# A change to a kernel

A Trainium2 kernel in raw Bass. Each change is traced through the code before it is run; then its result is given, and at the end why.

## The inputs

The reference program's inputs, by name, type and shape:

~~~text
x: float32 [8, 256, 128]
cond_8: float32 [8, 8]
L0_cond_W_base: float32 [128, 128]
L0_cond_b_base: float32 [128]
L0_cond_As: float32 [8, 16, 128]
L0_cond_Bs: float32 [8, 128, 16]
L0_ffn_ln_w: float32 [128]
L0_ffn_Wg: float32 [128, 8]
L0_ffn_bg: float32 [8]
L0_ffn_W1a: float32 [8, 128, 512]
L0_ffn_b1a: float32 [8, 512]
L0_ffn_W1b: float32 [8, 128, 512]
L0_ffn_b1b: float32 [8, 512]
L0_ffn_W2: float32 [8, 512, 128]
L0_ffn_b2: float32 [8, 128]
L1_cond_weight: float32 [8, 128, 128]
L1_cond_mask: float32 [128, 128]
L1_cond_bias: float32 [128]
L1_ffn_ln1_w: float32 [2, 128]
L1_ffn_ln1_b: float32 [2, 128]
L1_ffn_ln2_w: float32 [2, 128]
L1_ffn_ln2_b: float32 [2, 128]
L1_ffn_wq: float32 [2, 128, 128]
L1_ffn_wk: float32 [2, 128, 128]
L1_ffn_wv: float32 [2, 128, 128]
L1_ffn_wo: float32 [2, 128, 128]
L1_ffn_bq: float32 [2, 128]
L1_ffn_bk: float32 [2, 128]
L1_ffn_bv: float32 [2, 128]
L1_ffn_bo: float32 [2, 128]
L1_ffn_gate_w: float32 [2, 128, 8]
L1_ffn_gate_b: float32 [2, 8]
L1_ffn_e_w1: float32 [2, 8, 128, 512]
L1_ffn_e_b1: float32 [2, 8, 512]
L1_ffn_e_w2: float32 [2, 8, 512, 128]
L1_ffn_e_b2: float32 [2, 8, 128]
~~~

## The kernel

This version passes the check below. Parts that the changes do not touch are left out, as marked.

~~~python
from contextlib import ExitStack
import numpy as np
import concourse.bass as bass
from concourse import mybir
F32 = mybir.dt.float32
F32R = mybir.dt.float32r
BF16 = mybir.dt.bfloat16
U32 = mybir.dt.uint32
ALU = mybir.AluOpType
ACT = mybir.ActivationFunctionType
AX = mybir.AxisListType
B, S, D = 8, 256, 128
P = 128
N = B * S
NT = N // P
TPB = S // P
BLK = 512
NBLK = N // BLK
TB = BLK // P
E = 8
F = 512
FC = F // P
EC = NBLK * FC
CH = E * EC
H, HD = 16, 8
L = 2
HG = 4
NG = H // HG
SLOT = 32
LORA_SCALE = 2.0
RMS_EPS = float(np.finfo(np.float32).eps)
LN_EPS = 1e-5
ATT_SCALE = HD ** -0.5
NEG = -1e30
PARTS = 3
ROW_OF = [0, 3 * HD, 5 * HD]
MROW = 6 * HD
MROWS = 2
RING = 3
QK_LOADS = 2 * 6 + 1
SUNITS = 12
T_FREE = 3
S_FREE = 2
PROB_FREE = 2
OT_FREE = 2
BANK_FREE = 1
GEL_FREE = 4
U_FREE = 4
ACT_FREE = 4
U32_FREE = 4
def lay(items):
    table, at = {}, 0
    for name, n in items:
        table[name] = (at, at + n)
        at += n
    return table, at
COL, NCOL = lay([("ln_w", 1), ("ln1_w", L), ("ln1_b", L), ("ln2_w", L), ("ln2_b", L), ("bq", L), ("bk", L),
                 ("b1a", E * FC), ("b1b", E * FC), ("e_b1", E * FC)])
ROW, NROW = lay([("b_base", D), ("bias", D), ("bg", E), ("gate_b0", E), ("gate_b1", E), ("bv0", D), ("bv1", D),
                 ("bo0", D), ("bo1", D), ("cond", B * E), ("iota", E)])
class Signals:
    def __init__(self, sem, tag, names):
        self.all = {n: sem(f"{tag}_{n}") for n in names.split()}
    def __getattr__(self, name):
        return self.all[name]
def build(nc, xT, As, BsT, WbT, w_er, cols_in, rows_in, Wg, W1a, W1b, W2, b2, WT, maskT,
          att_in, e_w1, e_w2, e_b1s, out):
    we_dram = [nc.dram_tensor(f"we_dram{m}", [E, N], F32, kind="Internal").ap() for m in range(2)]
    qk_dram = nc.dram_tensor("qk_dram", [PARTS, 2, HD, H * S], BF16, kind="Internal").ap()
    ids_dram = nc.dram_tensor("ids_dram", [B, 2], U32, kind="Internal").ap()
    with ExitStack() as ctx:
        def sb(name, shape, dt=F32):
            return ctx.enter_context(nc.sbuf_tensor(name, shape, dt))
        def sem(name):
            return ctx.enter_context(nc.semaphore(name))
        bank = [ctx.enter_context(nc.psum_tensor(f"bank{i}", [P, BLK], F32)) for i in range(8)]
# ... lines 77 to 80 left out
        hT_hi = sb("hT_hi", [P, N], F32R)
        hT_lo = sb("hT_lo", [P, N], F32R)
        cols = sb("cols", [P, NCOL])
        rows = sb("rows", [P, NROW])
        ident = sb("ident", [P, P])
        ident_bf = sb("ident_bf", [P, P], BF16)
        mask_q = sb("mask_q", [P, 2 * P], BF16)
        mask_k = sb("mask_k", [P, 2 * P], BF16)
        weff = sb("weff", [P, B, D])
        stat = sb("stat", [P, NT, 6])
        mv = sb("mv", [P, NT, 2])
        var = sb("var", [P, NT])
        rstd = sb("rstd", [P, NT])
        half = sb("half", [P, NT])
# ... lines 95 to 110 left out
        qp = sb("qp", [P, RING, H * S], BF16)
        kp = sb("kp", [P, RING, H * S], BF16)
# ... lines 113 to 134 left out
        (prob, vaug, oT, qk32, qkr, qks, zn, zT, onorm, onT, orec, mmax, msp) = views([
            ([2, 3 * BLK], F32), ([RING, TPB, H, SLOT], F32), ([NG, S], F32), ([2, S], F32), ([2, S], F32),
            ([PARTS, 2, S], BF16), ([TPB, D], F32), ([S], F32), ([TPB, D], F32), ([S], F32), ([TPB, H], F32),
            ([TPB, H], F32), ([TPB, MROWS, H], BF16)])
# ... lines 139 to 148 left out
        def oseq_at(b):
            return oseq[:, bass.ds(b, 1)].rearrange("p a t d -> p (a t) d")
        def col(name, i=0):
            a = COL[name][0] + i
            return cols[:, a:a + 1]
        def row(name, n=P):
            a, b = ROW[name]
            return rows[0:n, a:b]
        def mid(v, n):
            return v.rearrange("p (a d) -> p a d", a=1).to_broadcast([v.shape[0], n, v.shape[1]])
        def last(v, n):
            return v.unsqueeze(2).to_broadcast([v.shape[0], v.shape[1], n])
# ... lines 161 to 164 left out
        moe = [Signals(sem, f"x{m}", "split a b act gate scaled hi lo y yT") for m in range(2)]
        PER = {}
        PER.update({n: B for n in "st ag var rstd zn zb zT_mm zT qk_mm qk v_mm v p1 r p2 p3 mhi msp mT_mm mT".split()})
        PER.update({n: SUNITS * B for n in "s_mm red t_mm exp".split()})
        PER.update({n: TPB * (B + 1) for n in "oTT rec on".split()})
        PER.update({n: B + 1 for n in "on_mm onT wo_mm z".split()})
        PER.update(vinit=3, av=NG * B, oT=2 * B, qk_st=16 * PARTS * B, qk_ld=16 * QK_LOADS * B, m_ld=16 * MROWS * B)
        att = Signals(sem, "a", " ".join(PER))
        q = Signals(sem, "q", "mean cw_in cw_mm cw b2_mm b2 a gel ug y yx t o store ids ids_ld weT weT_mm ones")
        w_ld = [sem(f"w_ld{n}") for n in range(2)]
        r_ld = [sem(f"r_ld{n}") for n in range(2)]
        q_w = [sem(f"q_w{n}") for n in range(4)]
        block = ctx.enter_context(nc.Block())
        def expert_dram(m):
            return ([W1a, W1b], W2) if m == 0 else ([e_w1[0]], e_w2[0])
        @block.sync
        def _(sp):
            for dst, src in ((xTs[:], xT), (As_sb, As), (BsT_sb, BsT), (WbT_sb, WbT), (wer, w_er)):
                sp.dma_start(dst, src).then_inc(g.ld_lora, 16)
            sp.dma_start(cols[:], cols_in).then_inc(g.ld_vec, 16)
            sp.dma_start(rows[:], rows_in.to_broadcast([P, NROW])).then_inc(g.ld_vec, 16)
            for dst, src in ((gate_sb[:], Wg), (b2_sb[:], b2), (wt, WT), (maskT_sb, maskT), (att_w[:], att_in)):
                sp.dma_start(dst, src).then_inc(g.ld_rest, 16)
            def prepare(m):
                s = prep[m]
                sp.wait_ge(s.weT, 1)
                sp.dma_start(we_dram[m].rearrange("e (t p) -> (e t) p", t=NT), weT[:]).then_inc(s.store, 16)
                sp.wait_ge(s.store, 16)
                sp.dma_start(weT8, we_dram[m]).then_inc(s.load, 16)
# ... lines 194 to 210 left out
            def attention(l):
                s = att
                def queries_keys(a, r):
                    sp.wait_ge(s.p3, l * PER["p3"] + a + 1)
                    sp.sem_inc(g.carry_sp, 1)
                    sp.wait_ge(s.qk_ld, l * PER["qk_ld"] + 16 * QK_LOADS * a)
                    sp.sem_inc(g.carry_sp, 1)
                    for n in range(PARTS):
                        sp.dma_start(qk_dram[n].rearrange("w d (h t) -> (d h) w t", h=H),
                                     qks[:, n]).then_inc(s.qk_st, 16)
                    sp.wait_ge(s.qk_st, l * PER["qk_st"] + 16 * PARTS * (a + 1))
                    sp.sem_inc(g.carry_sp, 1)
                    for i in range(PARTS):
                        n = PARTS - i
                        a0 = ROW_OF[i]
                        for w, ring in ((0, qp), (1, kp)):
                            for j in range(n):
                                part = i if w == 0 else j
                                sp.dma_start(
                                    ring[a0 + HD * j:a0 + HD * (j + 1), r, :].rearrange("d (h t) -> d h t", h=H),
                                    qk_dram[part, w].rearrange("d (h t) -> d h t", h=H)).then_inc(s.qk_ld, 16)
                    sp.dma_start(qp[MROW:MROW + MROWS, r, :], qp[2 * 32:2 * 32 + MROWS, r, :]).then_inc(s.qk_ld, 16)
                def maxima(b, r):
                    sp.wait_ge(s.mT, l * PER["mT"] + b + 1)
                    sp.sem_inc(g.carry_sp, 1)
                    dst = qp[MROW:MROW + MROWS, r, :].rearrange("r (h t) -> r h t", h=H)
                    for n in range(MROWS):
                        sp.dma_start(dst[n:n + 1], mT[n * H:(n + 1) * H, :]).then_inc(s.m_ld, 16)
                queries_keys(0, 0)
                queries_keys(1, 1)
                maxima(0, 0)
                def step(b, k, more_a, more_b):
                    if more_a:
                        sp.wait_ge(s.exp, l * PER["exp"] + T_FREE + SUNITS * b)
                        sp.sem_inc(g.carry_sp, 1)
                        queries_keys(b + 2, (k + 2) % RING)
                    if more_b:
                        maxima(b + 1, (k + 1) % RING)
# ... lines 249 to 265 left out
            def expert_loads(i, k):
                e = sp.value_load(ids[0:1, bass.ds(4 * i + k, 1)], min_val=0, max_val=E - 1)
                sp.wait_ge(q.y, 4 * i + k + 1)
                sp.sem_inc(g.carry_sp, 1)
                sp.dma_start(w1s[:, k, :], e_w1[1][bass.ds(e, 1), :, :].rearrange("a p f -> (a p) f")
                             ).then_inc(q_w[k], 16)
                sp.dma_start(w2s[:, k], second[bass.ds(e, 1)].rearrange("a p c d -> (a p) c d")
                             ).then_inc(q_w[k], 16)
                sp.dma_start(b1s[:, k, :], e_b1s[bass.ds(e, 1)].rearrange("a p c -> (a p) c")
                             ).then_inc(q_w[k], 16)
            def store(b):
                sp.wait_ge(q.o, b + 1)
                sp.sem_inc(g.carry_sp, 1)
                sp.dma_start(out[bass.ds(b, 1)].rearrange("a (t p) d -> p (a t) d", p=P), oseq_at(b)
                             ).then_inc(q.store, 16)
# ... lines 281 to 291 left out
        def _(pool):
# ... lines 293 to 296 left out
            pool.memset(half[:], -0.5).then_inc(g.masks, 1)
            pool.memset(mask_q[:], 0.0).then_inc(g.masks, 1)
            pool.memset(mask_k[:], 0.0).then_inc(g.masks, 1)
            pool.wait_ge(g.ident, 2)
            pool.tensor_copy(ident_bf[:], ident[:]).then_inc(g.ident, 1)
            pool.wait_ge(g.masks, 3)
            pool.affine_select(out=mask_q[:, P:2 * P], in_=mask_q[:, P:2 * P], compare_op=ALU.is_ge, fill=NEG,
                               base=0, pattern=[[-1, P]], channel_multiplier=1).then_inc(g.masks, 1)
            pool.affine_select(out=mask_k[:, 0:P], in_=mask_k[:, 0:P], compare_op=ALU.is_ge, fill=NEG,
                               base=0, pattern=[[1, P]], channel_multiplier=-1).then_inc(g.masks, 1)
            def power(before, after):
                pool.wait_ge(before, 1)
                pool.tensor_tensor(rstd[:], var[:], half[:], ALU.pow).then_inc(after, 1)
            power(g.ms, g.rms)
            pool.wait_ge(g.ld_rest, 16 * 5)
            pool.tensor_tensor(wt, wt, mid(maskT_sb, E), ALU.mult).then_inc(g.mixmask, 1)
            pool.memset(qp[:].bitcast(F32), 0.0).then_inc(g.pad, 1)
            pool.memset(kp[:].bitcast(F32), 0.0).then_inc(g.pad, 1)
            pool.wait_ge(g.pad, 2)
            pool.memset(kp[32:64, :, :], 1.0).then_inc(g.pad, 1)
            pool.wait_ge(g.pad, 3)
            pool.memset(z[:, 0:TPB, :], 0.0).then_inc(g.pad, 1)
# ... lines 319 to 330 left out
            def attention(l):
                s = att
                pool.wait_ge(moe[l].lo, U32_FREE + CH)
                v = vaug.rearrange("p r k h s -> p (r k h) s")
                pool.memset(v, 0.0).then_inc(s.vinit, 1)
                pool.memset(oT.rearrange("p a b -> p (a b)"), 1.0).then_inc(s.vinit, 1)
                pool.wait_ge(s.vinit, l * PER["vinit"] + 2)
                pool.memset(v[:, :, HD:HD + 1], 1.0).then_inc(s.vinit, 1)
                def norm(b):
                    pool.wait_ge(s.var, l * PER["var"] + b + 1)
                    pool.tensor_tensor(rstd[:, 0:TPB], var[:, 0:TPB], half[:, 0:TPB], ALU.pow).then_inc(s.rstd, 1)
                    pool.wait_ge(s.zn, l * PER["zn"] + b + 1)
                    zb = z[:, bass.ds(TPB * (b + 1), TPB), :]
                    pool.tensor_tensor(zb, zb, mid(row(f"bo{l}"), TPB), ALU.add).then_inc(s.zb, 1)
                norm(0)
                norm(1)
# ... lines 347 to 354 left out
        def _(act):
# ... lines 356 to 381 left out
                def nonlinear(i, kk):
                    k = 2 * EC * i + kk
                    e, c = kk // EC, kk % FC
                    act.wait_ge(s.a, k + 1)
                    if m == 0:
                        act.wait_ge(s.gate, k + 1)
                    else:
                        act.wait_ge(s.scaled, 2 * EC + k - 3)
                    act.activation(act_s[:, kk % 4, :], bank[kk % n_a][:], func,
                                   bias=bias1[:, e, 0, c:c + 1]).then_inc(s.act, 1)
                def high(i, kk):
                    k = 2 * EC * i + kk
                    act.wait_ge(s.scaled, 2 * EC + k + 1)
                    act.wait_ge(s.y, k + 1)
                    act.activation(u_hi[:, kk % U_FREE, :], u32[:, kk % U32_FREE, :], ACT.Copy).then_inc(s.hi, 1)
                def body(i, end):
                    for kk in range(2 * EC):
                        if kk + 2 < end:
                            if kk + 2 < 2 * EC:
                                nonlinear(i, kk + 2)
                            else:
                                nonlinear(i + 1, kk + 2 - 2 * EC)
                        high(i, kk)
# ... lines 405 to 411 left out
            def attention(l):
                s = att
                def norm_T(a):
                    act.wait_ge(s.zT_mm, l * PER["zT_mm"] + a + 1)
                    act.activation(zT, bank[0][:, 0:S], ACT.Identity, bias=col("ln1_b", l),
                                   scale=col("ln1_w", l)).then_inc(s.zT, 1)
                def part(a, n):
                    if n == 0:
                        act.wait_ge(s.qk, l * PER["qk"] + a + 1)
                        act.wait_ge(s.qk_st, l * PER["qk_st"] + 16 * PARTS * a)
                        act.activation(qks[:, 0], qk32, ACT.Copy).then_inc(s.p1, 1)
                    else:
                        act.wait_ge(s.r, l * PER["r"] + a + 1)
                        act.activation(qks[:, 1], qkr, ACT.Copy).then_inc(s.p2, 1)
                def exps(b, gr):
                    for t in range(3):
                        act.wait_ge(s.t_mm, l * PER["t_mm"] + SUNITS * b + 3 * gr + t + 1)
                        if t == 0:
                            act.wait_ge(s.av, l * PER["av"] + NG * b + gr + 1)
                        act.activation(prob[:, gr % 2, t * BLK:(t + 1) * BLK], bank[4 + t][:], ACT.Exp,
                                       scale=ATT_SCALE).then_inc(s.exp, 1)
                def attended(b, r):
                    act.wait_ge(s.av, l * PER["av"] + PROB_FREE + NG * b + 2 * r + 2)
                    act.wait_ge(s.oTT, l * PER["oTT"] + TPB * (b + 1))
                    act.activation(oT[:, 2 * r:2 * r + 2, :], bank[7][:].rearrange("p (g t) -> p g t", g=2),
                                   ACT.Copy).then_inc(s.oT, 1)
                def normal_T(d1):
                    act.wait_ge(s.on_mm, l * PER["on_mm"] + d1)
                    act.activation(onT, bank[0][:, 0:S], ACT.Copy).then_inc(s.onT, 1)
                def maxima_T(b):
                    act.wait_ge(s.mT_mm, l * PER["mT_mm"] + b + 1)
                    act.wait_ge(s.m_ld, l * PER["m_ld"] + 16 * MROWS * b)
                    act.activation(mT[:], bank[2][0:MROWS * H, 0:P].bitcast(BF16), ACT.Copy).then_inc(s.mT, 1)
                def step(b, more_a, more_b):
                    if more_a:
                        norm_T(b + 2)
                        part(b + 2, 0)
                    exps(b, 0)
                    if more_a:
                        part(b + 2, 1)
                    normal_T(b + 1)
                    exps(b, 1)
                    if more_b:
                        maxima_T(b + 1)
                    exps(b, 2)
                    attended(b, 0)
                    exps(b, 3)
                    attended(b, 1)
                if l == 0:
                    act.sem_inc(s.exp, T_FREE)
                    act.sem_inc(s.oT, OT_FREE)
                    act.sem_inc(s.onT, BANK_FREE)
                for a in range(2):
# ... lines 465 to 501 left out
        def _(dve):
            lines = [0]
            def line(ins):
                lines[0] += 1
                ins.then_inc(g.line, 1)
                dve.wait_ge(g.line, lines[0])
# ... lines 508 to 511 left out
            for j in range(2):
                dve.wait_ge(g.weff_mm, j + 1)
                dve.tensor_tensor(weff[:, 4 * j:4 * j + 4, :], bank[j][:].rearrange("p (b o) -> p b o", b=4),
                                  mid(WbT_sb, 4), ALU.add).then_inc(g.weff_ok, 1)
            dve.wait_ge(g.ld_vec, 32)
            for j in range(NBLK):
                dve.wait_ge(g.h0_mm, j + 1)
                dve.tensor_tensor(hn[:, TB * j:TB * (j + 1), :], bank[2 + j][:].rearrange("p (t o) -> p t o", t=TB),
                                  mid(row("b_base"), TB), ALU.add).then_inc(g.h0_ok, 1)
            dve.wait_ge(g.sq, NT)
            dve.tensor_scalar(var[:], stat[:, :, 0], 1.0 / D, RMS_EPS, ALU.mult, ALU.add).then_inc(g.ms, 1)
# ... lines 523 to 526 left out
            def layer_norm(s):
# ... lines 528 to 532 left out
                line(ins)
                dve.tensor_scalar(var[:], mv[:, :, 1], LN_EPS, None, ALU.add).then_inc(s.var, 1)
                dve.wait_ge(s.rstd, 1)
                for t in range(NT):
# ... lines 537 to 563 left out
            def prepare(m):
                s = prep[m]
                for j in range(NBLK):
                    v = slice(j * BLK, (j + 1) * BLK)
                    dve.wait_ge(s.hT, j + 1)
                    dve.tensor_copy(hT_hi[:, v], hT[:, v]).then_inc(s.hi, 1)
                    dve.wait_ge(s.hi, j + 1)
                    dve.tensor_tensor(hT_lo[:, v], hT[:, v], hT_hi[:, v].bitcast(F32), ALU.subtract
                                      ).then_inc(s.lo, 1)
                dve.wait_ge(s.logits, 1)
                route(s, P, NT, bank[2][:, 0:NT * E].rearrange("p (t e) -> p t e", t=NT),
                      row(("bg", "gate_b0")[m]))
# ... lines 576 to 585 left out
                def split(i, e, n):
                    w, low = which[min(n // 2, n_w - 1)], n % 2
                    exp = 2 * i + e
                    if n == 0:
                        dve.wait_ge(w_ld[e], 16 * (m * 3 * E // 2 + n_w * (i + 1)))
                        dve.wait_ge(s.y, EC * (exp - 1) + U_FREE) if not isinstance(exp, int) or exp > 0 else None
                        for j, name in enumerate(("b1a", "b1b") if m == 0 else ("e_b1",)):
                            dve.tensor_copy(bias1[:, e, j, :], cols[:, bass.ds(COL[name][0] + FC * exp, FC)])
                    if n // 2 >= n_w:
                        dve.sem_inc(s.split, 1)
                    elif not low:
                        dve.tensor_copy(whi[:, e, w, :], wraw[:, e, w, :]).then_inc(s.split, 1)
                    else:
                        dve.wait_ge(s.split, 12 + 6 * exp + n)
                        dve.tensor_tensor(wlo[:, e, w, :], wraw[:, e, w, :], whi[:, e, w, :].bitcast(F32),
                                          ALU.subtract).then_inc(s.split, 1)
                def gate(i, kk):
                    k = 2 * EC * i + kk
                    e, c = kk // EC, kk % FC
                    dve.wait_ge(s.b, k + 1)
                    dve.wait_ge(s.act, k + 1)
                    dve.wait_ge(s.scaled, 2 * EC + k - 1)
                    dve.scalar_tensor_tensor(out=gated[:, kk % 2, :], in0=bank[2 + kk % 2][:],
                                             scalar=bias1[:, e, 1, c:c + 1], in1=act_s[:, kk % 4, :],
                                             op0=ALU.add, op1=ALU.mult).then_inc(s.gate, 1)
                def scale(i, kk):
                    k = 2 * EC * i + kk
                    e, blk = kk // EC, kk % EC // FC
                    if kk % EC == 0:
                        dve.wait_ge(r_ld[e], 16 * (E // 2 + i + 1))
                    dve.wait_ge(s.act, k + 1)
                    dve.wait_ge(s.lo, k + 1)
                    dve.tensor_tensor(u32[:, kk % U32_FREE, :], act_s[:, kk % 4, :],
                                      wbc[:, e, blk * BLK:(blk + 1) * BLK], ALU.mult).then_inc(s.scaled, 1)
                def low(i, kk):
                    k = 2 * EC * i + kk
                    dve.wait_ge(s.hi, k + 1)
                    dve.tensor_tensor(u_lo[:, kk % U_FREE, :], u32[:, kk % U32_FREE, :],
                                      u_hi[:, kk % U_FREE, :].bitcast(F32), ALU.subtract).then_inc(s.lo, 1)
                def mix(i, n):
                    b, gg = 2 * i + n // E, n % E
                    a0 = ROW["cond"][0]
                    acc = weff[:, bass.ds(b, 1), :].rearrange("p a o -> p (a o)")
                    c = rows[:, bass.ds(a0 + E * b + gg, 1)]
                    if gg == 0:
                        dve.tensor_scalar(acc, wt[:, gg, :], c, None, ALU.mult).then_inc(g.mix, 1)
                    else:
                        dve.wait_ge(g.mix, 2 * E * i + n)
                        dve.scalar_tensor_tensor(out=acc, in0=wt[:, gg, :], scalar=c, in1=acc, op0=ALU.mult,
                                                 op1=ALU.add).then_inc(g.mix, 1)
# ... lines 636 to 673 left out
            def attention(l):
# ... lines 675 to 678 left out
                def norm(b):
                    for t in range(TPB):
                        ins = dve.bn_stats(stat[:, t, :], z[:, bass.ds(TPB * (b + 1) + t, 1), :].rearrange(
                            "p a d -> p (a d)"))
                    ins.then_inc(s.st, 1)
                    dve.wait_ge(s.st, l * PER["st"] + b + 1)
                    dve.sem_inc(g.carry_dve, 1)
                    for t in range(TPB):
                        ins = dve.bn_aggr(mv[:, t, :], stat[:, t, :])
                    ins.then_inc(s.ag, 1)
                    dve.wait_ge(s.ag, l * PER["ag"] + b + 1)
                    dve.tensor_scalar(var[:, 0:TPB], mv[:, 0:TPB, 1], LN_EPS, None, ALU.add).then_inc(s.var, 1)
                    dve.wait_ge(s.rstd, l * PER["rstd"] + b + 1)
                    dve.wait_ge(s.zT_mm, l * PER["zT_mm"] + b)
                    for t in range(TPB):
                        ins = dve.tensor_scalar(zn[:, t, :], z[:, bass.ds(TPB * (b + 1) + t, 1), :].rearrange(
                            "p a d -> p (a d)"), mv[:, t, 0:1], rstd[:, t:t + 1], ALU.subtract, ALU.mult)
                    ins.then_inc(s.zn, 1)
                def project(a, r):
                    dve.wait_ge(s.qk_mm, l * PER["qk_mm"] + a + 1)
                    dve.tensor_scalar(qk32[:, 0, :], bank[0][:, 0:S], col("bq", l), None, ALU.add)
                    dve.tensor_scalar(qk32[:, 1, :], bank[0][:, S:2 * S], col("bk", l), None, ALU.add
                                      ).then_inc(s.qk, 1)
                    dve.wait_ge(s.v_mm, l * PER["v_mm"] + a + 1)
                    for t in range(TPB):
                        ins = dve.tensor_tensor(
                            vaug[:, r, t, :, 0:HD], bank[1][:, t * P:(t + 1) * P].rearrange("p (h d) -> p h d", h=H),
                            row(f"bv{l}").rearrange("p (h d) -> p h d", h=H), ALU.add)
                    ins.then_inc(s.v, 1)
                def rest(a):
                    dve.wait_ge(s.p1, l * PER["p1"] + a + 1)
                    dve.tensor_tensor(qkr, qk32, qks[:, 0], ALU.subtract).then_inc(s.r, 1)
                def rest2(a):
                    dve.wait_ge(s.p2, l * PER["p2"] + a + 1)
                    dve.tensor_tensor(qks[:, 2], qkr, qks[:, 1], ALU.subtract).then_inc(s.p3, 1)
                def reduce(b, u):
                    dve.wait_ge(s.s_mm, l * PER["s_mm"] + SUNITS * b + u + 1)
                    n = 4 if u < 4 else 2
                    h = 4 * u if u < 4 else 2 * (u - 4)
                    dve.tensor_reduce(mmax[:, int(u >= 4), h:h + n], bank[2 + u % 2][:].rearrange(
                        "p (h k) -> p h k", h=n), AX.X, ALU.max).then_inc(s.red, 1)
                def minus_max(b):
                    dve.wait_ge(s.red, l * PER["red"] + S_FREE + SUNITS * (b + 1))
                    dve.wait_ge(s.mT_mm, l * PER["mT_mm"] + b)
                    dve.tensor_scalar(msp[:, :, 0, :], mmax, -1.0, None, ALU.mult).then_inc(s.mhi, 1)
                    dve.wait_ge(s.mhi, l * PER["mhi"] + b + 1)
                    dve.scalar_tensor_tensor(out=msp[:, :, 1, :], in0=mmax, scalar=-1.0, in1=msp[:, :, 0, :],
                                             op0=ALU.mult, op1=ALU.subtract).then_inc(s.msp, 1)
                def normalize(d1):
                    for t in range(TPB):
                        dve.wait_ge(s.oTT, l * PER["oTT"] + TPB * (d1 - 1) + t + 1)
                        v = bank[t][:].rearrange("p (h s) -> p h s", h=H)
                        dve.reciprocal(orec[:, t, :], v[:, :, HD]).then_inc(s.rec, 1)
                    for t in range(TPB):
                        v = bank[t][:].rearrange("p (h s) -> p h s", h=H)
                        dve.wait_ge(s.rec, l * PER["rec"] + TPB * (d1 - 1) + t + 1)
                        dve.tensor_tensor(onorm[:, t, :].rearrange("p (h d) -> p h d", h=H), v[:, :, 0:HD],
                                          last(orec[:, t, :], HD), ALU.mult).then_inc(s.on, 1)
                def residual(d1):
                    dve.wait_ge(s.wo_mm, l * PER["wo_mm"] + d1)
                    dve.wait_ge(s.zb, l * PER["zb"] + (B if isinstance(d1, int) and d1 > B else d1))
                    zb = z[:, bass.ds(TPB * (d1 - 1 + 1) - TPB, TPB), :]
                    dve.tensor_tensor(zb, zb, bank[1][:, 0:S].rearrange("p (t d) -> p t d", t=TPB), ALU.add
                                      ).then_inc(s.z, 1)
                def step(b, k, more_a, more_b):
                    if more_a:
                        norm(b + 2)
                    if more_b:
                        for u in range(0, 4):
                            reduce(b + 1, u)
                    if more_a:
                        if k is not None:
                            dve.wait_ge(s.av, l * PER["av"] + NG * b + PROB_FREE)
                        project(b + 2, (k + 2) % RING)
                        rest(b + 2)
                    normalize(b + 1)
                    if more_b:
                        for u in range(4, 6):
                            reduce(b + 1, u)
                    if more_a:
                        rest2(b + 2)
                    if more_b:
                        for u in range(6, SUNITS):
                            reduce(b + 1, u)
                        minus_max(b + 1)
                    residual(b + 1)
                dve.wait_ge(s.vinit, l * PER["vinit"] + 3)
                norm(0)
                project(0, 0)
                rest(0)
                rest2(0)
                norm(1)
# ... lines 771 to 797 left out
            line(dve.tensor_reduce(hmean, hT[:].rearrange("p (b t) -> p b t", b=B), AX.X, ALU.add))
            dve.tensor_scalar(hmean, hmean, 1.0 / S, None, ALU.mult).then_inc(q.mean, 1)
            dve.wait_ge(s.logits, 1)
            route(s, B, 1, bank[2][0:B, 0:E].rearrange("p (t e) -> p t e", t=1), row("gate_b1", B))
# ... lines 802 to 806 left out
            def scale6(i, k):
                n = 4 * i + k
                b = 2 * i + k // 2
                dve.wait_ge(q.gel, GEL_FREE + 2 * n + 2)
                dve.wait_ge(q.y, n + 3)
                dve.tensor_scalar(ug[:, k % 2], gel[:, k % 2], cw[:, bass.ds(b, 1), k % 2], None, ALU.mult
                                  ).then_inc(q.ug, 1)
# ... lines 814 to 828 left out
        def _(pe):
# ... lines 830 to 844 left out
            def transposes(s):
                for j in range(NBLK):
                    pe.wait_ge(s.hn, j + 1)
                    if j >= 2:
                        pe.wait_ge(s.hT, j - 1)
                    for t in range(TB):
                        mm = pe.transpose(bank[j % 2][:, t * P:(t + 1) * P], hn[:, TB * j + t, :], ident[:])
                    mm.then_inc(s.tr, 1)
            def prepare(m):
                s = prep[m]
                transposes(s)
                for t in range(NT):
                    if t % TB == 0:
                        pe.wait_ge(s.hT, t // TB + 1)
                    mm = pe.matmul(bank[2][:, t * E:(t + 1) * E], hT[:, t * P:(t + 1) * P], gate_sb[:, m, :],
                                   start=True, stop=True)
                mm.then_inc(s.logits, 1)
                pe.wait_ge(s.we, 1)
                pe.transpose(bank[3][:, 0:P], we[:].rearrange("p e t -> p (e t)"), ident[:]).then_inc(s.weT_mm, 1)
            def token_moe(m):
# ... lines 865 to 869 left out
                for j in range(NBLK):
                    pe.matmul(bank[4 + j][:], b2_sb[:, m, :], weT8[:, j * BLK:(j + 1) * BLK], start=True, stop=False,
                              skip_group_check=True)
                def three(dst, w, x, sl, start, done=None):
                    pe.matmul(dst, w[0], x[0], start=start, stop=False, skip_group_check=True)
                    pe.matmul(dst, w[0], x[1], start=False, stop=False, skip_group_check=True)
                    pe.matmul(dst, w[1], x[0], start=False, stop=True, skip_group_check=True).then_inc(done, 1)
                def first(i, kk):
                    k = 2 * EC * i + kk
# ... lines 879 to 889 left out
                def second(i, kk):
                    k = 2 * EC * i + kk
                    e, blk, c = kk // EC, kk % EC // FC, kk % FC
                    d = slice(c * D, (c + 1) * D)
                    pe.wait_ge(s.lo, U32_FREE + k + 1)
                    three(bank[4 + blk][:], (whi[:, e, 2, d], wlo[:, e, 2, d]),
                          (u_hi[:, kk % U_FREE, :], u_lo[:, kk % U_FREE, :]), None, False, s.y)
                lead = 3
                def body(i, last_pair):
                    for kk in range(2 * EC):
                        nk = kk + lead
                        if nk < 2 * EC:
                            first(i, nk)
                        elif not last_pair:
                            first(i + 1, nk - 2 * EC)
                        second(i, kk)
# ... lines 906 to 921 left out
            def attention(l):
                s = att
                pe.wait_ge(g.masks, 5)
                pe.wait_ge(g.pad, 4)
                pe.wait_ge(s.vinit, l * PER["vinit"] + 3)
                if l == 0:
                    pe.sem_inc(s.av, PROB_FREE)
                def norm_T(a):
                    pe.wait_ge(s.zn, l * PER["zn"] + a + 1)
                    for t in range(TPB):
                        mm = pe.transpose(bank[0][:, t * P:(t + 1) * P], zn[:, t, :], ident[:])
                    mm.then_inc(s.zT_mm, 1)
                def project(a):
                    pe.wait_ge(s.zT, l * PER["zT"] + a + 1)
                    pe.matmul(bank[0][:, 0:S], att_w[:, l, 0, :], zT, start=True, stop=True)
                    pe.matmul(bank[0][:, S:2 * S], att_w[:, l, 1, :], zT, start=True, stop=True).then_inc(s.qk_mm, 1)
                    for t in range(TPB):
                        mm = pe.matmul(bank[1][:, t * P:(t + 1) * P], zT[:, t * P:(t + 1) * P], att_w[:, l, 2, :],
                                       start=True, stop=True)
                    mm.then_inc(s.v_mm, 1)
                def scores(b, r, u):
                    pe.wait_ge(s.red, l * PER["red"] + SUNITS * b + u + 1)
                    if u == 0:
                        pe.wait_ge(s.qk_ld, l * PER["qk_ld"] + 16 * QK_LOADS * (b + 1))
                        pe.wait_ge(s.mT, l * PER["mT"] + b)
                    t = int(u >= 4)
                    n = 4 if u < 4 else 2
                    h0 = 4 * u if u < 4 else 2 * (u - 4)
                    keys = BLK // n
                    dst = bank[2 + u % 2]
                    pe.matmul(dst[:].rearrange("p (h k) -> p h k", h=n), ident_bf[:],
                              mid(mask_q[:, 2 * P - keys:2 * P], n), start=True, stop=False, skip_group_check=True)
                    for j in range(n):
                        h = (h0 + j) * S
                        mm = pe.matmul(dst[:, j * keys:(j + 1) * keys], qp[:, r, h + t * P:h + (t + 1) * P],
                                       kp[:, r, h:h + keys], start=False, stop=True, skip_group_check=True)
                    mm.then_inc(s.s_mm, 1)
                def scores_T(b, r, gr):
                    if gr == 0:
                        pe.wait_ge(s.m_ld, l * PER["m_ld"] + 16 * MROWS * (b + 1))
                    for t in range(3):
                        pe.wait_ge(s.exp, l * PER["exp"] + SUNITS * b + 3 * gr + t + 1)
                        n = 2 if t < 2 else 4
                        kt = int(t == 2)
                        keys, width = slice(kt * P, (kt + 1) * P), BLK // n
                        dst = bank[4 + t]
                        pe.matmul(dst[:].rearrange("p (h k) -> p h k", h=n), ident_bf[:], mid(mask_k[:, 0:width], n),
                                  start=True, stop=False, skip_group_check=True)
                        for j in range(n):
                            h = (HG * gr + (2 * t + j if t < 2 else j)) * S
                            mm = pe.matmul(dst[:, j * width:(j + 1) * width], kp[:, r, h + kt * P:h + (kt + 1) * P],
                                           qp[:, r, h + kt * P:h + S], start=False, stop=True,
                                           skip_group_check=True)
                        mm.then_inc(s.t_mm, 1)
                def attend(b, r, gr):
                    pe.wait_ge(s.exp, l * PER["exp"] + T_FREE + SUNITS * b + 3 * gr + 3)
                    pe.wait_ge(s.v, l * PER["v"] + b + 1)
                    if gr % 2 == 0:
                        pe.wait_ge(s.oT, l * PER["oT"] + OT_FREE + 2 * b + gr // 2)
                    for j in range(HG):
                        pe.matmul(bank[7][SLOT * j:SLOT * (j + 1), (gr % 2) * S:(gr % 2 + 1) * S],
                                  vaug[:, r, 0, HG * gr + j, :], prob[:, gr % 2, j * S:(j + 1) * S], start=True,
                                  stop=False, skip_group_check=True)
                    for j in range(HG):
                        mm = pe.matmul(bank[7][SLOT * j:SLOT * (j + 1), (gr % 2) * S + P:(gr % 2 + 1) * S],
                                       vaug[:, r, 1, HG * gr + j, :],
                                       prob[:, gr % 2, 2 * BLK + j * P:2 * BLK + (j + 1) * P], start=False, stop=True,
                                       skip_group_check=True)
                    mm.then_inc(s.av, 1)
                def attended_T(d1, n_a):
                    pe.wait_ge(s.oT, l * PER["oT"] + OT_FREE + 2 * (d1 - 1))
                    pe.wait_ge(s.onT, l * PER["onT"] + BANK_FREE + d1 - 1)
                    pe.wait_ge(s.z, l * PER["z"] + BANK_FREE + d1 - 1)
                    pe.wait_ge(s.qk, l * PER["qk"] + n_a)
                    pe.wait_ge(s.v, l * PER["v"] + n_a)
                    for t in range(TPB):
                        for gr in range(NG):
                            mm = pe.transpose(bank[t][:, gr * P:(gr + 1) * P], oT[:, gr, t * P:(t + 1) * P], ident[:])
                        mm.then_inc(s.oTT, 1)
                def normal_T(d1):
                    pe.wait_ge(s.on, l * PER["on"] + TPB * d1)
                    for t in range(TPB):
                        mm = pe.transpose(bank[0][:, t * P:(t + 1) * P], onorm[:, t, :], ident[:])
                    mm.then_inc(s.on_mm, 1)
                def output(d1):
                    pe.wait_ge(s.onT, l * PER["onT"] + BANK_FREE + d1)
                    for t in range(TPB):
                        mm = pe.matmul(bank[1][:, t * P:(t + 1) * P], onT[:, t * P:(t + 1) * P], att_w[:, l, 3, :],
                                       start=True, stop=True)
                    mm.then_inc(s.wo_mm, 1)
                def maxima_T(b):
                    pe.wait_ge(s.msp, l * PER["msp"] + b + 1)
                    for t in range(TPB):
                        mm = pe.transpose(bank[2][0:MROWS * H, 0:P].bitcast(BF16)[:, t * P:(t + 1) * P],
                                          msp[:, t].rearrange("p r h -> p (r h)"), ident_bf[:])
                    mm.then_inc(s.mT_mm, 1)
                def step(b, k, more_a, more_b):
                    r, r1 = k % RING, (k + 1) % RING
                    if more_b:
                        scores(b + 1, r1, 0)
                        scores(b + 1, r1, 1)
                    if more_a:
                        pe.wait_ge(s.onT, l * PER["onT"] + BANK_FREE + b)
                        norm_T(b + 2)
                    if more_b:
                        scores(b + 1, r1, 2)
                        scores(b + 1, r1, 3)
                    if more_a:
                        pe.wait_ge(s.z, l * PER["z"] + BANK_FREE + b)
                        project(b + 2)
                    scores_T(b, r, 0)
                    attended_T(b + 1, b + 3 if more_a else B)
                    if more_b:
                        for u in range(4, 8):
                            scores(b + 1, r1, u)
                    scores_T(b, r, 1)
                    normal_T(b + 1)
                    attend(b, r, 0)
                    if more_b:
                        for u in range(8, SUNITS):
                            scores(b + 1, r1, u)
                        maxima_T(b + 1)
                    output(b + 1)
                    scores_T(b, r, 2)
                    attend(b, r, 1)
                    scores_T(b, r, 3)
                    attend(b, r, 2)
                    attend(b, r, 3)
                for a in range(2):
                    norm_T(a)
                    project(a)
                for u in range(SUNITS):
                    scores(0, 0, u)
                maxima_T(0)
# ... lines 1056 to 1087 left out
            def first6(i, k):
                n = 4 * i + k
                pe.wait_ge(q_w[k], 48 * (i + 1))
                pe.wait_ge(q.gel, GEL_FREE + 2 * n - 2)
                tok = hT[:, bass.ds(S * (2 * i + k // 2), S)]
                for c in range(FC):
                    mm = pe.matmul(bank[2 * (k % 2) + c // 2][:, (c % 2) * S:(c % 2 + 1) * S],
                                   w1s[:, k, c * P:(c + 1) * P], tok, start=True, stop=True)
                    if c % 2:
                        mm.then_inc(q.a, 1)
            def second6(i, k):
                n = 4 * i + k
                pe.wait_ge(q.ug, n + 3)
                for c in range(FC):
                    mm = pe.matmul(bank[4 + k // 2][:, 0:S], w2s[:, k, c, :], ug[:, k % 2, c, :],
                                   start=(k % 2 == 0 and c == 0), stop=(k % 2 == 1 and c == FC - 1))
                mm.then_inc(q.y, 1)
# ... lines 1105 to 1121 left out
def kernel(x, cond_8, L0_cond_W_base, L0_cond_b_base, L0_cond_As, L0_cond_Bs, L0_ffn_ln_w, L0_ffn_Wg, L0_ffn_bg,
# ... lines 1123 to 1130 left out
    def npa(a):
        return _np.asarray(a)
    def dim_major(w):
        w = npa(w)
        return w.reshape(w.shape[:-1] + (H, HD)).swapaxes(-1, -2).reshape(w.shape)
    def chunks(b):
        return npa(b).reshape(-1, P).T
# ... lines 1138 to 1163 left out
    for name, a in arrays.items():
        a = _np.ascontiguousarray(a)
        feeds[f"in_{name}"] = a
        args.append(nc.dram_tensor(f"in_{name}", a.shape, _mybir.dt.from_np(a.dtype), kind="ExternalInput").ap())
    args.append(nc.dram_tensor("out_0", (B, S, D), F32, kind="ExternalOutput").ap())
# ... lines 1169 to 1172 left out
~~~

## The check

Each version is built for the chip and then run in the instruction-level simulator with its race detector on. The run must end, and the outputs must be finite and agree with the reference within bounds. A version can fail by a data race, a semaphore race, a deadlock, NaN or inf, wrong values, a read of memory that it has not written, or a refusal by the build. The simulator fills memory that was never written with NaN and refuses most reads of bytes that still belong to an earlier tile.

## Change 1, to the kernel above

~~~diff
--- before.py
+++ after.py
@@ -84,8 +84,8 @@
         rows = sb("rows", [P, NROW])
         ident = sb("ident", [P, P])
         ident_bf = sb("ident_bf", [P, P], BF16)
-        mask_q = sb("mask_q", [P, 2 * P], BF16)
-        mask_k = sb("mask_k", [P, 2 * P], BF16)
+        mask_q = sb("mask_q", [P, P], BF16)
+        mask_k = sb("mask_k", [P, P], BF16)
         weff = sb("weff", [P, B, D])
         stat = sb("stat", [P, NT, 6])
         mv = sb("mv", [P, NT, 2])
@@ -300,9 +300,9 @@
             pool.wait_ge(g.ident, 2)
             pool.tensor_copy(ident_bf[:], ident[:]).then_inc(g.ident, 1)
             pool.wait_ge(g.masks, 3)
-            pool.affine_select(out=mask_q[:, P:2 * P], in_=mask_q[:, P:2 * P], compare_op=ALU.is_ge, fill=NEG,
+            pool.affine_select(out=mask_q[:], in_=mask_q[:], compare_op=ALU.is_ge, fill=NEG,
                                base=0, pattern=[[-1, P]], channel_multiplier=1).then_inc(g.masks, 1)
-            pool.affine_select(out=mask_k[:, 0:P], in_=mask_k[:, 0:P], compare_op=ALU.is_ge, fill=NEG,
+            pool.affine_select(out=mask_k[:], in_=mask_k[:], compare_op=ALU.is_ge, fill=NEG,
                                base=0, pattern=[[1, P]], channel_multiplier=-1).then_inc(g.masks, 1)
             def power(before, after):
                 pool.wait_ge(before, 1)
@@ -445,17 +445,18 @@
                 def step(b, more_a, more_b):
                     if more_a:
                         norm_T(b + 2)
-                        part(b + 2, 0)
                     exps(b, 0)
                     if more_a:
+                        part(b + 2, 0)
+                    exps(b, 1)
+                    if more_a:
                         part(b + 2, 1)
+                    exps(b, 2)
                     normal_T(b + 1)
-                    exps(b, 1)
+                    attended(b, 0)
+                    exps(b, 3)
                     if more_b:
                         maxima_T(b + 1)
-                    exps(b, 2)
-                    attended(b, 0)
-                    exps(b, 3)
                     attended(b, 1)
                 if l == 0:
                     act.sem_inc(s.exp, T_FREE)
@@ -744,24 +745,26 @@
                     if more_a:
                         norm(b + 2)
                     if more_b:
-                        for u in range(0, 4):
+                        for u in range(4):
                             reduce(b + 1, u)
                     if more_a:
-                        if k is not None:
-                            dve.wait_ge(s.av, l * PER["av"] + NG * b + PROB_FREE)
+                        dve.wait_ge(s.av, l * PER["av"] + NG * b + PROB_FREE)
                         project(b + 2, (k + 2) % RING)
                         rest(b + 2)
+                    if more_b:
+                        reduce(b + 1, 4)
+                        reduce(b + 1, 5)
+                    if more_a:
+                        rest2(b + 2)
                     normalize(b + 1)
                     if more_b:
-                        for u in range(4, 6):
+                        for u in range(6, 10):
                             reduce(b + 1, u)
-                    if more_a:
-                        rest2(b + 2)
+                    residual(b + 1)
                     if more_b:
-                        for u in range(6, SUNITS):
-                            reduce(b + 1, u)
+                        reduce(b + 1, 10)
+                        reduce(b + 1, 11)
                         minus_max(b + 1)
-                    residual(b + 1)
                 dve.wait_ge(s.vinit, l * PER["vinit"] + 3)
                 norm(0)
                 project(0, 0)
@@ -949,13 +952,12 @@
                     h0 = 4 * u if u < 4 else 2 * (u - 4)
                     keys = BLK // n
                     dst = bank[2 + u % 2]
-                    pe.matmul(dst[:].rearrange("p (h k) -> p h k", h=n), ident_bf[:],
-                              mid(mask_q[:, 2 * P - keys:2 * P], n), start=True, stop=False, skip_group_check=True)
                     for j in range(n):
                         h = (h0 + j) * S
-                        mm = pe.matmul(dst[:, j * keys:(j + 1) * keys], qp[:, r, h + t * P:h + (t + 1) * P],
-                                       kp[:, r, h:h + keys], start=False, stop=True, skip_group_check=True)
-                    mm.then_inc(s.s_mm, 1)
+                        pe.matmul(dst[:, j * keys:(j + 1) * keys], qp[:, r, h + t * P:h + (t + 1) * P],
+                                  kp[:, r, h:h + keys], start=True, stop=False, skip_group_check=True)
+                    pe.matmul(dst[:].rearrange("p (h k) -> p h k", h=n)[:, :, keys - P:keys], ident_bf[:],
+                              mid(mask_q[:], n), start=False, stop=True, skip_group_check=True).then_inc(s.s_mm, 1)
                 def scores_T(b, r, gr):
                     if gr == 0:
                         pe.wait_ge(s.m_ld, l * PER["m_ld"] + 16 * MROWS * (b + 1))
@@ -965,14 +967,12 @@
                         kt = int(t == 2)
                         keys, width = slice(kt * P, (kt + 1) * P), BLK // n
                         dst = bank[4 + t]
-                        pe.matmul(dst[:].rearrange("p (h k) -> p h k", h=n), ident_bf[:], mid(mask_k[:, 0:width], n),
-                                  start=True, stop=False, skip_group_check=True)
                         for j in range(n):
                             h = (HG * gr + (2 * t + j if t < 2 else j)) * S
-                            mm = pe.matmul(dst[:, j * width:(j + 1) * width], kp[:, r, h + kt * P:h + (kt + 1) * P],
-                                           qp[:, r, h + kt * P:h + S], start=False, stop=True,
-                                           skip_group_check=True)
-                        mm.then_inc(s.t_mm, 1)
+                            pe.matmul(dst[:, j * width:(j + 1) * width], kp[:, r, h + kt * P:h + (kt + 1) * P],
+                                      qp[:, r, h + kt * P:h + S], start=True, stop=False, skip_group_check=True)
+                        pe.matmul(dst[:].rearrange("p (h k) -> p h k", h=n)[:, :, 0:P], ident_bf[:], mid(mask_k[:], n),
+                                  start=False, stop=True, skip_group_check=True).then_inc(s.t_mm, 1)
                 def attend(b, r, gr):
                     pe.wait_ge(s.exp, l * PER["exp"] + T_FREE + SUNITS * b + 3 * gr + 3)
                     pe.wait_ge(s.v, l * PER["v"] + b + 1)
@@ -1017,35 +1017,34 @@
                     mm.then_inc(s.mT_mm, 1)
                 def step(b, k, more_a, more_b):
                     r, r1 = k % RING, (k + 1) % RING
-                    if more_b:
-                        scores(b + 1, r1, 0)
-                        scores(b + 1, r1, 1)
+                    def maxima_scores(u):
+                        if more_b:
+                            scores(b + 1, r1, u)
+                            scores(b + 1, r1, u + 1)
+                    maxima_scores(0)
                     if more_a:
                         pe.wait_ge(s.onT, l * PER["onT"] + BANK_FREE + b)
                         norm_T(b + 2)
-                    if more_b:
-                        scores(b + 1, r1, 2)
-                        scores(b + 1, r1, 3)
+                    scores_T(b, r, 0)
+                    maxima_scores(2)
                     if more_a:
                         pe.wait_ge(s.z, l * PER["z"] + BANK_FREE + b)
                         project(b + 2)
-                    scores_T(b, r, 0)
+                    scores_T(b, r, 1)
+                    maxima_scores(4)
                     attended_T(b + 1, b + 3 if more_a else B)
-                    if more_b:
-                        for u in range(4, 8):
-                            scores(b + 1, r1, u)
-                    scores_T(b, r, 1)
+                    attend(b, r, 0)
+                    maxima_scores(6)
+                    scores_T(b, r, 2)
                     normal_T(b + 1)
-                    attend(b, r, 0)
-                    if more_b:
-                        for u in range(8, SUNITS):
-                            scores(b + 1, r1, u)
-                        maxima_T(b + 1)
+                    maxima_scores(8)
+                    attend(b, r, 1)
                     output(b + 1)
-                    scores_T(b, r, 2)
-                    attend(b, r, 1)
+                    maxima_scores(10)
                     scores_T(b, r, 3)
                     attend(b, r, 2)
+                    if more_b:
+                        maxima_T(b + 1)
                     attend(b, r, 3)
                 for a in range(2):
                     norm_T(a)
~~~

### Trace

1. The diff, hunk by hunk.
- Hunk 1: `mask_q`, `mask_k` shrink from `[P, 2*P]` to `[P, P]` bf16.
- Hunk 2: both `affine_select` calls cover the whole mask; `g.masks` counts unchanged.
- Hunk 3: ScalarE `step` reordered; touches `s.p1`, `s.p2`, `s.onT`, `s.mT`, `s.exp`, banks 0, 2, 4 to 7.
- Hunk 4: VectorE `step` reordered; the `s.av` wait loses its `k is not None` guard.
- Hunk 5: `scores`, banks 2 and 3: head matmuls first, each `start=True`; mask matmul last, `start=False`, carrying `s.s_mm`.
- Hunk 6: `scores_T`, banks 4 to 6: the same inversion, carrying `s.t_mm`.
- Hunk 7: TensorE `step` reordered; `maxima_T(b + 1)` moves between `attend(b, r, 2)` and `attend(b, r, 3)`.

2. Masks. Both are memset whole, `pool.wait_ge(g.masks, 3)` precedes the selects, and TensorE waits `g.masks >= 5`. With `pattern=[[-1, P]]`, `channel_multiplier=1`, column j keeps 0 where p - j >= 0, the triangle the old half held. Shapes: for u < 4, n = 4, keys = 128, output `[:, :, 0:128]` is [128, 4, 128]; for u >= 4, n = 2, keys = 256, output `[:, :, 128:256]` is [128, 2, 128]. `mid(mask_q[:], n)` matches both.

3. Accumulation in `scores`. Does the mask add onto every head's scores? The Trainium skill, "PSUM — Partial Sum Buffer", states that a first matmul clears the written-bits of the whole 2 KiB bank on the quadrants it writes, and that a matmul without that flag overwrites where the bit is clear. Each `bank[i]` is [128, 512] fp32, one bank; each head matmul writes 128 partitions, all four quadrants. For u = 0 on bank 2:
- j = 0: bits cleared, set on columns 0:128.
- j = 1: whole bank cleared, set on 128:256 only.
- j = 2: cleared, set on 256:384.
- j = 3: cleared, set on 384:512.
- Mask, `start=False`, columns 0:512: overwrites 0:384 with 0 or NEG, adds on 384:512.

Heads 0 to 2 lose their scores, and their `mmax` for t = 0 is 0, from the diagonal entry. For u = 4: j = 1 clears the bits of j = 0, so columns 128:256 are overwritten and 384:512 are added. The old order had one `start=True`, on the full-bank mask matmul; now only the last head of each unit is right.

4. Accumulation in `scores_T`. For t = 0, n = 2, width = 256: j = 0 writes 0:256, j = 1 clears the bank and writes 256:512. The mask covers 0:128 (overwrite) and 256:384 (add). Head `HG*gr` then has, for keys 0 to 127 and queries 0 to 127, exp(0) = 1 on the allowed triangle and 0 elsewhere: uniform attention. For t = 2, n = 4, width = 128: three of four heads are overwritten, so keys 128 to 255 get weight 1 while keys 0 to 127 get exp(`ATT_SCALE`·(s - m)). The check follows the written-bits, so `prob` is wrong in every group, batch and layer.

5. Does it turn non-finite? Head 3 at t = 0 is last in `scores` (u = 0) and last in `scores_T` (t = 1, j = 1): right. Head 1 is last in `scores_T` (t = 0, j = 1) but has maximum 0 from step 3, so its exponent is `ATT_SCALE`·s unshifted. Overflow needs a scaled score near 88, unlikely for layer-normed inputs with HD = 8. Each query keeps its diagonal entry, weight 1 or exp of a moderate number, so the `reciprocal` of the ones column stays finite. Every column read by `tensor_reduce` and `Exp` has been written. Finite and wrong is what remains.

6. Deadlock in the new order? Steady step b, layer offsets dropped; `s.red` is read with the `S_FREE` = 2 offset that `minus_max` implies (its initial increment is left out).
- scores 0, 1 need reduces of the previous step. `norm_T(b+2)` needs VectorE `norm`, first in its step, then ScalarE `norm_T`, first in its step.
- `scores_T(0)` needs `s.exp >= 12b+1..3`, met by `T_FREE` at b = 0, and `s.m_ld >= 32(b+1)` from the previous step's `maxima_T`.
- scores 2, 3 need reduces 0, 1; `project` needs `s.zT`; `scores_T(1)` needs `exps(b, 0)`, whose `s.av >= 4b+1` is met.
- VectorE `project` waits `s.av >= 4b+2`: at b = 0 the initial 2, at b = 1 the value 6 after four attends. The same line shows that the unguarded wait cannot block.
- `part(0)`, `rest`, reduces 4, 5, `exps(1)` (`s.av >= 4b+2`), `part(1)`, `rest2` follow in a chain without a cycle.
- `attended_T` needs `s.qk`, `s.v >= b+3`; then `normalize`, `attend(0)`, scores 6, 7 (reduces 4, 5), `scores_T(2)`, `normal_T`, scores 8, 9 (reduces 6, 7 after `normalize`).
- `exps(2)` needs `s.av >= 4b+3`, given by `attend(0)`; ScalarE `normal_T` follows and frees `output`; `attended(0)` needs `attend(1)`, issued before `output`.
- scores 10, 11, `scores_T(3)`, `attend(2)` (`s.oT >= 2+2b+1`), `exps(3)` (`s.av >= 4b+4`).
- TensorE `maxima_T` needs `minus_max` after `residual` and reduces 10, 11; `attend(3)` needs `s.exp >= 12b+15`, and `exps(3)` precedes ScalarE `maxima_T`.

At b = 6 and 7 the guarded pieces drop in pairs on all engines. No cycle appears; prologue and epilogue are left out.

7. Races from the reorder.
- Bank 2: the `maxima_T` transpose waits `s.msp`, behind `s.red >= 2+12(b+2)`, so reduce 10 is done. The next `scores` at u = 0 waits `s.mT >= b+2`, closing the ScalarE read.
- Bank 0: `norm_T` waits `s.onT`; `project` waits `s.zT`; `attended_T` waits `s.qk`; `normal_T` waits `s.on`.
- Bank 1: `output` follows `s.onT`, which follows `s.on`; the next `project` waits `s.z >= 2+b`.
- `oT`: `attended` waits `s.oTT >= 2(b+1)`. Bank 7: `attend` waits `s.oT` for even gr.
- `mmax`: reduce 0 of the next step follows the `s.msp` instruction, with `norm` between when more_a. At b = 6 it is ordered through `s.s_mm`, `s.mT`, `s.mT_mm`, `s.msp`.
- Ring slot (k+2) % 3: the loads wait `s.exp >= 3+12b`, after the last `scores_T` of step b-1.
- `s.s_mm` on the last matmul: the Trainium skill, "TensorE: Matmul & The Clock Gate", states matmuls finish in program order, so one increment covers the unit.

8. Weighing. The reorders show no cycle and no open race in the printed lines. The overwrite of steps 3 and 4 is certain on every schedule. A builder refusal is a small risk; overflow to inf is possible but remote. The forecast is a run that ends with finite outputs outside the bounds.

Verdict before the run: it gives wrong values (chance of passing: 4 in 100).

### Result

The version produced NaN or inf.

~~~text
NonfiniteError: dt.float32@bank4_set:[[512, 128], [1, 512]]_acted has 89 nonfinite elements, 0.13580322265625%
~~~

## Trying a fix

Steps 3 and 4 found the fault: each head's `start=True` clears the earlier heads' bits. Step 5 named the overflow path but called it unlikely: in `bank4`, head `HG * gr + 1` has an unshifted exponent, the likely source of the 89 nonfinite elements (0.1358 percent of 128 × 512).

~~~diff
--- before.py
+++ after.py
@@ -956,5 +956,5 @@
                         h = (h0 + j) * S
                         pe.matmul(dst[:, j * keys:(j + 1) * keys], qp[:, r, h + t * P:h + (t + 1) * P],
-                                  kp[:, r, h:h + keys], start=True, stop=False, skip_group_check=True)
+                                  kp[:, r, h:h + keys], start=(j == 0), stop=False, skip_group_check=True)
                     pe.matmul(dst[:].rearrange("p (h k) -> p h k", h=n)[:, :, keys - P:keys], ident_bf[:],
                               mid(mask_q[:], n), start=False, stop=True, skip_group_check=True).then_inc(s.s_mm, 1)
@@ -971,5 +971,5 @@
                             h = (HG * gr + (2 * t + j if t < 2 else j)) * S
                             pe.matmul(dst[:, j * width:(j + 1) * width], kp[:, r, h + kt * P:h + (kt + 1) * P],
-                                      qp[:, r, h + kt * P:h + S], start=True, stop=False, skip_group_check=True)
+                                      qp[:, r, h + kt * P:h + S], start=(j == 0), stop=False, skip_group_check=True)
                         pe.matmul(dst[:].rearrange("p (h k) -> p h k", h=n)[:, :, 0:P], ident_bf[:], mid(mask_k[:], n),
                                   start=False, stop=True, skip_group_check=True).then_inc(s.t_mm, 1)
~~~

With `start=(j == 0)` the bank's bits are cleared once per unit. Later heads find clear bits on their own columns and overwrite old data, and the closing mask matmul adds onto every head, so the maxima and the shifted scores agree again. Semaphore counts and space stay the same. The remaining risk is a race or deadlock in the reordered steps that the nonfinite values hid; the printed waits show none, so a pass is likely. Chance of passing: 88 in 100.

The patched version passed the check.

The pass confirms that the two `start=(j == 0)` lines cure the fault in the simulator (the patched version was not run on a chip). The smaller masks, the closing mask matmuls and all the reorders stay, so nothing of the change is given up. The run shows no race or deadlock in the reordered steps. No run tested either line alone, nor any reorder by itself. The overflow reading was not tested separately.

## Why change 1 failed

The rule is from the Trainium skill, "PSUM — Partial Sum Buffer": a matmul with `start=True` clears the written-bits of the whole bank on the quadrants it writes, and one with `start=False` overwrites where a bit is clear. Before the change, the single `start=True` of a unit sat on the full-bank mask matmul, which set the bits of all 512 columns, so every head added. By the skill page a chip also computes wrong numbers, without an error.

Only bank 4 pairs intact scores with a maximum that can lie below them. In `scores`, u < 4, the first three heads of a unit get `mmax` 0 for queries 0 to 127. In `scores_T`, j = 1 of t = 0 keeps its real scores, so columns 256:384 reach `ACT.Exp` unshifted, and a raw score above about 251 (88.7·√8) overflows fp32. The head `HG * gr + 3`, intact in banks 5 and 6, has a right maximum. Columns 128:256 of banks 4 and 5 also keep real scores, for queries 128 to 255 and keys 0 to 127. The maximum of those heads is spoilt only on keys 128 to 255, so it still covers these scores and they cannot overflow. Overflow remains the likely reading.

The trace in hindsight. Steps 3 and 4 found the fault and their column counts hold. Step 5 then isolated the path to overflow and dismissed it: "Overflow needs a scaled score near 88, unlikely for layer-normed inputs with HD = 8." The normed input passes through `ln1_w`, `att_w`, `bq` and `bk`, whose magnitudes are not printed, so nothing printed bounds the scores; "exp of a moderate number" rests on the same assumption. The printed code gave a weak hint the other way: it splits q and k into `PARTS = 3` bf16 pieces and runs a whole `scores` pass to obtain the maximum, which provides for large scores without showing them. "Finite and wrong is what remains" is therefore false, and step 8's "possible but remote" was misjudged; `exps` runs long before any comparison of outputs, so a nonfinite value is met first. Steps 6 and 7 named no second fault, and the patched version passed with all the reorders in place.

To carry over. When a change to PSUM `start` flags corrupts a softmax maximum while some head's scores still reach `Exp` intact, treat overflow as the likely first failure unless printed code bounds the scores. A layer norm ahead of unprinted weights is not such a bound.
